# A change to a kernel

A Trainium2 kernel in raw Bass. Each change is traced through the code before it is run; then its result is given, and at the end why.

## The inputs

From the reference program:

~~~python
kernel_name = 'mk_gnn_ffn_d2_gnn_r32_d09f75'
~~~

The reference program's inputs, by name, type and shape:

~~~text
x: float32 [3125, 256]
src: int32 [50000]
dst: int32 [50000]
edge_weight: float32 [50000]
L0_gnn_W1: float32 [256, 256]
L0_gnn_W2: float32 [256, 256]
L0_ffn_gate_w: float32 [256, 8]
L0_ffn_gate_b: float32 [8]
L0_ffn_w1: float32 [8, 256, 1024]
L0_ffn_b1: float32 [8, 1024]
L0_ffn_w2: float32 [8, 1024, 256]
L0_ffn_b2: float32 [8, 256]
L1_gnn_W1: float32 [256, 256]
L1_gnn_a1_src: float32 [4, 64]
L1_gnn_a1_dst: float32 [4, 64]
L1_gnn_b1: float32 [256]
L1_gnn_ln_g: float32 [256]
L1_gnn_ln_b: float32 [256]
L1_gnn_W2: float32 [256, 256]
L1_gnn_a2_src: float32 [1, 256]
L1_gnn_a2_dst: float32 [1, 256]
L1_gnn_b2: float32 [256]
L1_ffn_W_gat: float32 [256, 16]
L1_ffn_att_src: float32 [4, 4]
L1_ffn_att_dst: float32 [4, 4]
L1_ffn_b_gat: float32 [16]
L1_ffn_ln_gamma: float32 [16]
L1_ffn_ln_beta: float32 [16]
L1_ffn_W1: float32 [4, 256, 512]
L1_ffn_b1: float32 [4, 512]
L1_ffn_W2: float32 [4, 512, 256]
L1_ffn_b2: float32 [4, 256]
L1_ffn_edge_index: int32 [2, 32768]
~~~

## The kernel

This version passes the check below. Parts that the changes do not touch are left out, as marked.

~~~python
from contextlib import ExitStack
import concourse.bass as bass
from concourse import mybir
P = 128
D = 256
N = 3125
T = 25
NP_ = T * P
TAIL = N - (T - 1) * P
U = 5
TURNS = T // U
E0 = 50000
B = 7
NBLK = 56
EPAD = NBLK * B * P
ROWE = B * P
DEPTH = 4
AHEAD = 2
NONE = T
VIS = NBLK * T + 4
TURNS2 = NBLK * T // 2 + 1
E1 = 32768
FB = 8
FNBLK = E1 // (FB * P)
NEXP = 8
# ... lines 26 to 40 left out
I32 = mybir.dt.int32
U32 = mybir.dt.uint32
X_ = mybir.AxisListType.X
ds = bass.ds
class Steps:
    def __init__(self, eng, sem, start=0):
        self.eng, self.sem, self.at = eng, sem, start
    def __call__(self, ins):
        ins.then_inc(self.sem, 1)
        self.at = self.at + 1
        self.eng.wait_ge(self.sem, self.at)
# ... lines 52 to 58 left out
        self.nc.clear_and_free_semaphores(self.sems)
        self.nc.all_engine_barrier()
    def sb(self, name, shape, dt=F32):
        return self.ctx.enter_context(self.nc.sbuf_tensor(f"{self.name}_{name}", shape, dt))
    def sem(self, name):
        self.sems.append(self.nc.alloc_semaphore(f"{self.name}_{name}"))
        return self.sems[-1]
class Memory:
    pass
def dup(ap, k):
    p, a = ap.shape
    return ap.rearrange("p (a o) -> p a o", o=1).broadcast_to([p, a, k])
def alloc(nc, ctx, m):
    def sb(name, shape, dt=F32):
        return ctx.enter_context(nc.sbuf_tensor(name, shape, dt))
    m.X = sb("X", [P, T, D])
    m.ACCX = sb("ACC", [P, T + 1, D + GH])
    m.ACC = m.ACCX[:, 0:T, :]
    m.XN = sb("XN", [P, T, D])
    m.iota = sb("iota", [P, NP_ + P])
    m.pcol = sb("pcol", [P, 1])
    m.ident = sb("ident", [P, P])
    m.upper = sb("upper", [P, P])
    m.ones = sb("ones", [P, P])
    m.pen = sb("pen", [P, 1])
    m.own = sb("own", [P, 1])
    m.src = sb("src_t", [P, NBLK, B], U32)
    m.dw = sb("dw_t", [P, NBLK, 2, B])
    m.tiles = sb("tiles", [1, TURNS2], I32)
    m.blocks = sb("blocks", [1, TURNS2], I32)
    m.cum = sb("cum", [1, AHEAD + NBLK], I32)
    m.fsrc = sb("fsrc", [P, FB, FNBLK], U32)
    m.fdst = sb("fdst", [P, FB, FNBLK], U32)
    m.flo = sb("flo", [P, FB, FNBLK])
    m.fhi = sb("fhi", [P, FB, FNBLK])
    m.mean = sb("mean", [P, T])
    m.rstd = sb("rstd", [P, T])
    m.XT = m.XN[:].rearrange("p t d -> p (t d)").rearrange("p (k n) -> p k n", k=2)
    m.vec = sb("vec", [P, 2, D])
    m.gscale = sb("gscale", [P, T])
    m.gidx = sb("gidx", [P, T], U32)
    m.gate = sb("gate", [P, T, KEXP])
    m.EDU = sb("EDU", [P, T, 2 * GH])
    m.EDB = sb("EDB", [P, T + 1, 6 * GH], BF16)
    m.W = {k: sb(f"W_{k}", [P, 2, n]) for k, n in
           (("c1", D), ("c2", D), ("g1", D + 8), ("g2", D + 2), ("gate", 8), ("gat", 24))}
    m.ps = ctx.enter_context(nc.psum_tensor("ps", [P, 8, 512], F32))
def prepare(nc, m, A):
    with Phase(nc, "prep") as f:
        raw = f.sb("raw", [NBLK, 2, ROWE], I32)
        rawf = f.sb("rawf", [NBLK, 3, ROWE])
        fraw = f.sb("fraw", [FNBLK, 2, FB * P], I32)
        frawf = f.sb("frawf", [FNBLK, 4, FB * P])
        bi = f.sb("bi", [NBLK, 2], I32)
        bf = f.sb("bf", [NBLK, 2])
        cnt = f.sb("cnt", [NBLK, 4])
# ... lines 115 to 120 stand in the diff
        s_base = f.sem("base")
        s_vis = f.sem("vis")
        s_r16 = f.sem("r16")
        s_rd = f.sem("rd")
        att = f.sb("att", [P, 4 * D + 32])
        prod = f.sb("prod", [P, 4 * D + 32])
        s_in = f.sem("in")
        s_fill = f.sem("fill")
        s_edge = f.sem("edge")
        s_iota = f.sem("iota")
        s_v = f.sem("v")
        s_tr = f.sem("tr")
        s_cp = f.sem("cp")
        s_row = f.sem("row")
        s_zero = f.sem("zero")
        full = E0 // ROWE
        rest = E0 - full * ROWE
        zrow = 15 * P
        with nc.Block() as block:
            @block.sync
            def _(sp):
                sp.dma_start(m.W["c1"][:], A["L0_gnn_W1"].rearrange("(k p) n -> p k n", p=P)).then_inc(s_in, 16)
                sp.dma_start(m.W["c2"][:], A["L0_gnn_W2"].rearrange("(k p) n -> p k n", p=P)).then_inc(s_in, 16)
                sp.dma_start(m.W["g1"][:, :, 0:D], A["L1_gnn_W1"].rearrange("(k p) n -> p k n", p=P)).then_inc(s_in, 16)
                sp.dma_start(m.W["g2"][:, :, 0:D], A["L1_gnn_W2"].rearrange("(k p) n -> p k n", p=P)).then_inc(s_in, 16)
                sp.dma_start(m.W["gate"][:], A["L0_ffn_gate_w"].rearrange("(k p) n -> p k n", p=P)).then_inc(s_in, 16)
                sp.dma_start(m.W["gat"][:, :, 0:16], A["L1_ffn_W_gat"].rearrange("(k p) n -> p k n", p=P)).then_inc(s_in, 16)
                for k, name in enumerate(("L1_gnn_a1_src", "L1_gnn_a1_dst", "L1_gnn_a2_src", "L1_gnn_a2_dst")):
                    sp.dma_start(att[:, k * D:(k + 1) * D],
                                 A[name].rearrange("a b -> (a b)").partition_broadcast(P)).then_inc(s_in, 16)
                for k, name in enumerate(("L1_ffn_att_src", "L1_ffn_att_dst")):
                    sp.dma_start(att[:, 4 * D + 16 * k:4 * D + 16 * k + 16],
                                 A[name].rearrange("a b -> (a b)").partition_broadcast(P)).then_inc(s_in, 16)
                sp.wait_ge(s_fill, 3)
                for k, name in enumerate(("src", "dst")):
                    sp.dma_start(raw[0:full, k, :], A[name][0:full * ROWE].rearrange("(b e) -> b e", e=ROWE)).then_inc(s_edge, 16)
                    sp.dma_start(raw[full:full + 1, k, 0:rest], A[name][full * ROWE:E0].rearrange("(b e) -> b e", b=1)).then_inc(s_edge, 16)
                sp.dma_start(rawf[0:full, 2, :], A["edge_weight"][0:full * ROWE].rearrange("(b e) -> b e", e=ROWE)).then_inc(s_edge, 16)
                sp.dma_start(rawf[full:full + 1, 2, 0:rest], A["edge_weight"][full * ROWE:E0].rearrange("(b e) -> b e", b=1)).then_inc(s_edge, 16)
                for k in range(2):
                    sp.dma_start(fraw[:, k, :], A["L1_ffn_edge_index"][k].rearrange("(b e) -> b e", e=FB * P)).then_inc(s_edge, 16)
                sp.wait_ge(s_in, 12 * 16)
                sp.wait_ge(s_edge, 8 * 16)
                sp.wait_ge(s_r16, 1)
                sp.dma_start(m.drows[:, :], rows16[:]).then_inc(s_rd, 16)
                sp.wait_ge(s_rd, 16)
            @block.scalar
            def _(act):
                act.wait_ge(s_fill, 4)
                act.dma_start(m.X[:, 0:T - 1, :], A["x"][0:(T - 1) * P, :].rearrange("(t p) d -> p t d", p=P)).then_inc(s_zero, 16)
                act.dma_start(m.X[0:TAIL, T - 1, :], A["x"][(T - 1) * P:N, :]).then_inc(s_zero, 16)
                act.wait_ge(s_fill, 5)
                zero = m.XN[:, 0:15, :]
                for k in range(2):
                    act.dma_start(m.slots[k * zrow:(k + 1) * zrow, :].rearrange("(p a) d -> p a d", p=P), zero).then_inc(s_zero, 16)
                act.dma_start(m.slots[2 * zrow:2 * zrow + P, :], m.XN[:, 0, :]).then_inc(s_zero, 16)
# ... lines 177 to 184 left out
            def _(v):
# ... lines 186 to 190 left out
                step = Steps(v, s_v)
# ... lines 192 to 200 left out
                for k in range(2):
                    for name, heads, base in (("g1", 4, 0), ("g2", 1, 2 * D)):
                        w = m.W[name]
# ... lines 204 to 207 left out
                    for a in range(2):
                        w = m.W["gat"]
                        step(v.tensor_tensor(prod[:, 0:16], w[:, k, 0:16], att[:, 4 * D + 16 * a:4 * D + 16 * a + 16], ALU.mult))
                        step(v.tensor_reduce(w[:, k, 16 + 4 * a:20 + 4 * a],
                                             prod[:, 0:16].rearrange("p (h c) -> p h c", h=4), X_, ALU.add))
                v.wait_ge(s_edge, 8 * 16)
                step(v.tensor_copy(rawf[:, 0:2, :], raw[:]))
                step(v.tensor_reduce(bf[:, 0:1], rawf[:, 1, :], X_, ALU.min))
                step(v.tensor_reduce(bf[:, 1:2], rawf[:, 1, :], X_, ALU.max))
                step(v.tensor_copy(bi[:], bf[:]))
                step(v.tensor_scalar(bi[:], bi[:], 7, None, ALU.logical_shift_right))
                step(v.tensor_copy(bf[:], bi[:]))
                step(v.tensor_copy(frawf[:, 0:2, :], fraw[:]))
                step(v.tensor_scalar(fraw[:, 0, :], fraw[:, 1, :], 7, None, ALU.logical_shift_right))
                step(v.tensor_scalar(fraw[:, 1, :], fraw[:, 1, :], P - 1, None, ALU.bitwise_and))
                step(v.tensor_copy(frawf[:, 2:4, :], fraw[:]))
                v.sem_inc(s_row, 1)
                v.tensor_copy(rows16[:], rawf[:, 1, :]).then_inc(s_r16, 1)
                n = 0
                for k, out in ((0, m.src[:]), (1, m.dw[:, :, 0, :]), (2, m.dw[:, :, 1, :])):
                    n += 1
                    v.wait_ge(s_tr, n)
                    v.tensor_copy(out.rearrange("p b j -> p j b"), m.ps[:, 0, 0:B * NBLK].rearrange("p (j b) -> p j b", j=B)).then_inc(s_cp, 1)
                for k, out in enumerate((m.fsrc, m.fdst, m.fhi, m.flo)):
                    n += 1
                    v.wait_ge(s_tr, n)
                    v.tensor_copy(out[:], m.ps[:, 0, 0:FB * FNBLK].rearrange("p (j b) -> p j b", j=FB)).then_inc(s_cp, 1)
                step(v.tensor_tensor(cnt[:, 0:1], bf[:, 1:2], bf[:, 0:1], ALU.subtract))
                step(v.tensor_scalar(cnt[:, 0:1], cnt[:, 0:1], 1.0, None, ALU.add))
                v.sem_inc(s_base, 1)
                v.wait_ge(s_sum, 1)
                step(v.tensor_copy(cnt[:, 1:2], m.ps[0:NBLK, 1, 0:1]))
                v.sem_inc(s_base, 1)
                step(v.tensor_tensor(cnt[:, 2:3], cnt[:, 1:2], cnt[:, 0:1], ALU.subtract))
                step(v.tensor_tensor(cnt[:, 3:4], bf[:, 0:1], cnt[:, 2:3], ALU.subtract))
                io = m.iota[0:NBLK, 0:VIS]
                step(v.tensor_scalar(inb2[:], io, cnt[:, 1:2], None, ALU.is_lt))
                step(v.scalar_tensor_tensor(out=inb[:], in0=io, scalar=cnt[:, 2:3], in1=inb2[:], op0=ALU.is_ge, op1=ALU.mult))
                v.sem_inc(s_base, 1)
                v.wait_ge(s_sum, 2)
                v.memset(m.cum[:], 0).then_inc(s_vis, 1)
                v.wait_ge(s_vis, 1)
                step(v.tensor_copy(m.cum[:, AHEAD:AHEAD + NBLK], m.ps[0:1, 1, 0:NBLK]))
                for k in range(3):
                    v.wait_ge(s_sum, 3 + k)
                    step(v.tensor_copy(seq[:, k, 1:VIS + 1].rearrange("p (a c) -> p a c", a=3), m.ps[0:1, 2:5, 0:VIS // 3]))
                    v.sem_inc(s_vis, 1)
                tl, bl, on = seq[:, 0, 1:VIS + 1], seq[:, 1, 1:VIS + 1], seq[:, 2, 1:VIS + 1]
                step(v.tensor_tensor(tl, tl, m.iota[0:1, 0:VIS], ALU.add))
                step(v.scalar_tensor_tensor(out=tl, in0=tl, scalar=-float(NONE), in1=on, op0=ALU.add, op1=ALU.mult))
                step(v.tensor_scalar(tl, tl, float(NONE), None, ALU.add))
                step(v.scalar_tensor_tensor(out=bl, in0=bl, scalar=-float(NBLK - 1), in1=on, op0=ALU.add, op1=ALU.mult))
                step(v.tensor_scalar(bl, bl, float(NBLK - 1), None, ALU.add))
                step(v.memset(seq[:, 0, 0:1], float(NONE)))
                def pick(k, at):
                    return seq[:, k, at:at + 2 * TURNS2 - 1:2]
                step(v.scalar_tensor_tensor(out=half[:, 0, :], in0=pick(0, 1), scalar=32.0, in1=pick(0, 0), op0=ALU.mult, op1=ALU.add))
                step(v.scalar_tensor_tensor(out=half[:, 0, :], in0=pick(0, 2), scalar=1024.0, in1=half[:, 0, :], op0=ALU.mult, op1=ALU.add))
# ... lines 266 to 273 stand in the diff
                n = 0
                for k in (0, 1, 2):
                    if n:
                        pe.wait_ge(s_cp, n)
                    for j in range(B):
                        last = pe.transpose(m.ps[:, 0, j * NBLK:(j + 1) * NBLK], rawf[:, k, j * P:(j + 1) * P],
                                            m.ident[0:NBLK, 0:NBLK])
                    last.then_inc(s_tr, 1)
                    n += 1
                for k in range(4):
                    pe.wait_ge(s_cp, n)
                    for j in range(FB):
                        last = pe.transpose(m.ps[:, 0, j * FNBLK:(j + 1) * FNBLK], frawf[:, k, j * P:(j + 1) * P],
                                            m.ident[0:FNBLK, 0:FNBLK])
                    last.then_inc(s_tr, 1)
                    n += 1
                pe.wait_ge(s_base, 1)
                pe.matmul(m.ps[0:NBLK, 1, 0:1], m.upper[0:NBLK, 0:NBLK], cnt[:, 0:1], start=True, stop=True).then_inc(s_sum, 1)
                pe.wait_ge(s_base, 2)
                pe.transpose(m.ps[0:1, 1, 0:NBLK], cnt[:, 1:2], m.ident[0:NBLK, 0:NBLK]).then_inc(s_sum, 1)
                pe.wait_ge(s_base, 3)
                for k, col in enumerate((cnt[:, 3:4], m.pcol[0:NBLK, 0:1], m.ones[0:NBLK, 0:1])):
                    pe.wait_ge(s_vis, k + 1)
                    for a in range(3):
                        last = pe.matmul(m.ps[0:1, 2 + a, 0:VIS // 3], col, inb[:, a * (VIS // 3):(a + 1) * (VIS // 3)],
                                         start=True, stop=True)
                    last.then_inc(s_sum, 1)
def row_moments(nc, m, name, src):
    with Phase(nc, name) as f:
        st = f.sb("st", [P, U, 6])
        mv = f.sb("mv", [P, U, 2])
        s_st = f.sem("st")
        s_mv = f.sem("mv")
        s_cp = f.sem("cp")
        s_v = f.sem("v")
        s_sq = f.sem("sq")
        s_turn = f.sem("turn")
        with nc.Block() as block:
            @block.vector
            def _(v):
                with v.Fori(0, TURNS) as i:
                    for j in range(U):
                        v.bn_stats(st[:, j, :], src[:, ds(U * i + j, 1), :]).then_inc(s_st, 1)
                    v.wait_ge(s_cp, 2 * i)
                    for j in range(U):
                        v.wait_ge(s_st, U * i + j + 1)
                        v.sem_inc(s_turn, 1)
                        v.bn_aggr(mv[:, j, :], st[:, j, :]).then_inc(s_mv, 1)
                    v.wait_ge(s_mv, U * i + U)
                    v.tensor_copy(m.mean[:, ds(U * i, U)], mv[:, :, 0]).then_inc(s_cp, 1)
                    v.tensor_scalar(m.rstd[:, ds(U * i, U)], mv[:, :, 1], EPS, None, ALU.add).then_inc(s_cp, 1)
                v.wait_ge(s_sq, 1)
                v.reciprocal(m.rstd[:], m.rstd[:]).then_inc(s_v, 1)
            @block.scalar
            def _(act):
                act.wait_ge(s_cp, 2 * TURNS)
                act.activation(m.rstd[:], m.rstd[:], ACT.Sqrt).then_inc(s_sq, 1)
def project(nc, m, name, kind, w, cols, heads=0, table=None, vecs=None):
    full = cols + heads
    with Phase(nc, name) as f:
# ... lines 334 to 342 left out
        s_v = f.sem("v")
# ... lines 344 to 347 left out
        with nc.Block() as block:
            @block.sync
            def _(sp):
                if table is not None:
# ... lines 352 to 358 left out
            def _(v):
                step = Steps(v, s_v)
                with v.Fori(0, TURNS) as i:
                    for j in range(U):
# ... lines 363 to 368 left out
                            continue
                        src = m.X[:, ds(t, 1), :] if kind == "ln" else m.ACC[:, ds(t, 1), 0:D]
                        ins = v.tensor_scalar(xs[:, j, :], src, m.mean[:, ds(t, 1)], m.rstd[:, ds(t, 1)],
                                              ALU.subtract, ALU.mult)
                        if kind == "relu":
                            base = 3 * t
                            ins.then_inc(s_v, 1)
                            v.wait_ge(s_v, base + 1)
                            v.tensor_tensor(xs[:, j, :], xs[:, j, :], vecs[0], ALU.mult).then_inc(s_v, 1)
                            v.wait_ge(s_v, base + 2)
                            v.tensor_tensor(xs[:, j, :], xs[:, j, :], vecs[1], ALU.add).then_inc(s_v, 1)
                            v.wait_ge(s_v, base + 3)
                            ins = v.tensor_scalar(xs[:, j, :], xs[:, j, :], 0.0, None, ALU.max)
                        ins.then_inc(s_xs, 1)
            @block.scalar
            def _(act):
                act.sem_inc(s_xt, U)
                act.sem_inc(s_out, U)
                if keep_x:
                    act.sem_inc(s_keep, U)
                with act.Fori(0, TURNS) as i:
                    for j in range(U):
                        t = U * i + j
                        if keep_x:
                            act.wait_ge(s_xs, t + 1)
                            act.copy(m.XN[:, ds(t, 1), :], xs[:, j, :]).then_inc(s_keep, 1)
                        act.wait_ge(s_tr, U + t + 1)
                        act.wait_ge(s_mm, t + 1)
                        pt = p_turn(j).rearrange("p (k n) -> p k n", k=2)
                        if keep_xt:
                            act.copy(m.XT[:, :, ds(P * t, P)], pt)
                        act.copy(xt[:, j, :, :], pt).then_inc(s_xt, 1)
                    for j in range(U):
                        t = U * i + j
                        act.wait_ge(s_mm, U + t + 1)
                        if heads:
                            act.copy(m.EDU[:, ds(t, 1), 0:heads], m.ps[:, j, cols:full])
                        act.copy(m.ACC[:, ds(t, 1), 0:cols], m.ps[:, j, 0:cols]).then_inc(s_out, 1)
            @block.tensor
            def _(pe):
                pe.sem_inc(s_tr, U)
                pe.sem_inc(s_mm, U)
                with pe.Fori(0, TURNS) as i:
                    for j in range(U):
                        t = U * i + j
                        pe.wait_ge(s_xs, t + 1)
                        pe.wait_ge(s_out, t + 1)
                        for k in range(2):
                            ins = pe.transpose(p_turn(j)[:, k * P:(k + 1) * P], xs[:, j, k * P:(k + 1) * P], m.ident[:])
                        ins.then_inc(s_tr, 1)
                    for j in range(U):
                        t = U * i + j
                        pe.wait_ge(s_xt, U + t + 1)
                        for k in range(2):
                            ins = pe.matmul(m.ps[:, j, 0:full], xt[:, j, k, :], w[:, k, 0:full],
# ... lines 424 to 462 stand in the diff
        for q in range(DEPTH):
            pool.wait_ge(s_ix[q], 16 * (i + 1))
            pool.sem_inc(s_turn, 1)
            for j in range(B):
                pool.indirect_dma_start(
                    out=G[:, q, j, :], out_offset=None, in_=table[:, :],
                    in_offset=bass.IndirectOffsetOnAxis(ap=ix[:, q, j:j + 1], axis=0),
                ).then_inc(s_rows[q], 16)
def convolve(nc, m, name, table):
    with Phase(nc, name) as f:
        G = f.sb("G", [P, DEPTH, B, D])
        ix = f.sb("ix", [P, DEPTH, B], U32)
        dw = f.sb("dw", [P, 2, 2, B])
        S = f.sb("S", [P, 2, B, P])
        s_zero = f.sem("zero")
        s_ix = [f.sem(f"ix{q}") for q in range(DEPTH)]
        s_rows = [f.sem(f"rows{q}") for q in range(DEPTH)]
        s_ready = f.sem("ready")
        s_free = f.sem("free")
        s_turn = f.sem("turn")
        s_dw = f.sem("dw")
        s_S = f.sem("S")
        s_mm = f.sem("mm")
        s_add = f.sem("add")
        with nc.Block() as block:
            @block.sync
            def _(sp):
                feed(sp, m, ix, s_ix, s_rows, s_ready, s_mm, s_free)
            @block.gpsimd
            def _(pool):
                gather_rows(pool, G, ix, table, s_ix, s_rows, s_turn)
            @block.vector
            def _(v):
                v.memset(m.ACC[:], 0.0).then_inc(s_zero, 1)
                v.wait_ge(s_zero, 1)
                v.sem_inc(s_add, 1)
                def place(n, p, t, b):
                    if n is not p:
                        v.wait_ge(s_mm, n)
                        v.wait_ge(s_S, n - 1)
                    v.tensor_copy(dw[:, p, :, :], m.dw[:, ds(b, 1), :, :].rearrange("p o a j -> p (o a) j")).then_inc(s_dw, 1)
                    v.wait_ge(s_dw, n + 1)
                    for j in range(B):
                        ins = v.tensor_scalar(S[:, p, j, :], m.iota[:, ds(P * t, P)], dw[:, p, 0, j:j + 1],
                                              dw[:, p, 1, j:j + 1], ALU.is_equal, ALU.mult)
                    ins.then_inc(s_S, 1)
                def add(n, p, t):
                    v.wait_ge(s_mm, n + 2)
                    v.wait_ge(s_add, n + 1)
                    v.tensor_tensor(m.ACCX[:, ds(t, 1), 0:D], m.ACCX[:, ds(t, 1), 0:D],
                                    m.ps[:, p:p + 1, 0:D], ALU.add).then_inc(s_add, 1)
                t, b = visit_turn(nc, v, m, 0)
                place(0, 0, t[1], b[0])
                place(1, 1, t[2], b[1])
                add(0, 0, t[1])
# ... lines 518 to 527 left out
            def _(pe):
                pe.sem_inc(s_mm, 1)
                turns = visit_turns(pe, m)
                with pe.Fori(0, turns) as i:
                    t, b = visit_turn(nc, pe, m, i)
                    for p in range(2):
# ... lines 534 to 536 left out
                        for j in range(B):
                            ins = pe.matmul(m.ps[:, p, 0:D], S[:, p, j, :], G[:, ds(b[p] % DEPTH, 1), j, :],
                                            start=(j == 0), stop=(j == B - 1))
                        ins.then_inc(s_mm, 1)
def self_loops(nc, m, name, hc, H, edu_table, loops):
    with Phase(nc, name) as f:
        es = f.sb("es", [P, T, H])
# ... lines 544 to 547 left out
        s_v = f.sem("v")
# ... lines 549 to 556 left out
        with nc.Block() as block:
            @block.vector
            def _(v):
                step = Steps(v, s_v)
                step(v.tensor_copy(es[:], m.ACC[:, :, hc:hc + H]))
                step(v.tensor_scalar(es[:, T - 1, :], es[:, T - 1, :], m.pen[:, 0:1], None, ALU.add))
                v.tensor_reduce(top[:], es[:].rearrange("p t h -> p h t"), X_, ALU.max).then_inc(s_top, 1)
# ... lines 564 to 568 left out
                if edu_table is None:
                    rest = m.EDU[:, :, 0:2 * H]
                    step(v.tensor_copy(left[:], rest))
                    for k in range(3):
                        part = m.EDB[:, 0:T, 2 * H * k:2 * H * (k + 1)]
                        step(v.tensor_copy(part, left[:]))
                        if k < 2:
                            step(v.tensor_tensor(left[:], left[:], part, ALU.subtract))
# ... lines 577 to 598 left out
            def _(sp):
                sp.wait_ge(s_edu, 1)
                if edu_table is None:
                    return
                sp.dma_start(edu_table.rearrange("(t p) c -> p t c", p=P), m.EDU[:, :, 0:2 * H]).then_inc(s_dma, 16)
                sp.wait_ge(s_dma, 16)
def edge_weights(v, act_sem, exp_sem, step, z, g_es, d_ed, d_bound):
    step(v.tensor_tensor(z, g_es, d_ed, ALU.add))
    step(v.scalar_tensor_tensor(out=z, in0=z, scalar=SLOPE, in1=z, op0=ALU.mult, op1=ALU.max))
    v.tensor_tensor(z, z, d_bound, ALU.subtract).then_inc(act_sem, 1)
def attend(nc, m, name, H, table):
    W = D + H
    with Phase(nc, name) as f:
        G = f.sb("G", [P, DEPTH, B, W])
        ix = f.sb("ix", [P, DEPTH, B], U32)
        rows = f.sb("rows", [P, DEPTH, ROWE], U16)
        M = f.sb("M", [P, 2, B, W])
        S = f.sb("S", [P, 2, B, P])
        ST = f.sb("ST", [P, 2, B, P], BF16)
        tcol = f.sb("tcol", [P, T + 1])
        eb = f.sb("eb", [P, 2, B, 2 * H])
        z = f.sb("z", [P, 2, B, H])
        s_ix = [f.sem(f"ix{q}") for q in range(DEPTH)]
        s_rows = [f.sem(f"rows{q}") for q in range(DEPTH)]
        s_rowsin = [f.sem(f"rowsin{q}") for q in range(DEPTH)]
        s_dready = f.sem("dready")
        s_ready = f.sem("ready")
        s_free = f.sem("free")
        s_turn = f.sem("turn")
        s_col = f.sem("col")
        s_ST = f.sem("ST")
        s_ed = f.sem("ed")
        s_v = f.sem("v")
        s_z = f.sem("z")
        s_w = f.sem("w")
        s_S = f.sem("S")
        s_msg = f.sem("msg")
        s_mm = f.sem("mm")
        s_add = f.sem("add")
        with nc.Block() as block:
            @block.sync
            def _(sp):
                feed(sp, m, ix, s_ix, s_rows, s_ready, s_msg, s_free, rows, s_rowsin, s_dready)
            @block.gpsimd
            def _(pool):
                gather_rows(pool, G, ix, table, s_ix, s_rows, s_turn)
            @block.scalar
            def _(act):
                turns = visit_turns(act, m)
                with act.Fori(0, turns) as i:
                    for p in range(2):
                        n = 2 * i + p
                        act.wait_ge(s_z, n + 1)
                        act.wait_ge(s_mm, n + 1)
                        act.activation(M[:, p, :, D:W], z[:, p, :, :], ACT.Exp).then_inc(s_w, 1)
            @block.vector
            def _(v):
                v.tensor_scalar(tcol[:], m.iota[:, 0:(T + 1) * P:P], m.pcol[:, 0:1], None, ALU.add).then_inc(s_col, 1)
                v.wait_ge(s_col, 1)
                v.sem_inc(s_msg, 1)
# ... lines 659 to 697 stand in the diff
                    v.tensor_tensor(m.ACCX[:, ds(t, 1), 0:W], m.ACCX[:, ds(t, 1), 0:W],
# ... lines 699 to 711 stand in the diff
            def _(pe):
                pe.sem_inc(s_mm, 2)
                def find(n, p, t):
                    pe.wait_ge(s_ST, n + 1)
                    if n is not p:
                        pe.wait_ge(s_v, 4 * n - 7)
                    for j in range(B):
                        ins = pe.matmul(m.ps[:, 2 + p, j * 6 * H:(j + 1) * 6 * H], ST[:, p, j, :],
                                        m.EDB[:, ds(t, 1), 0:6 * H], start=True, stop=True)
                    ins.then_inc(s_ed, 1)
                def sums(n, p):
                    pe.wait_ge(s_S, n + 1)
                    pe.wait_ge(s_msg, n + 2)
                    if n is not p:
                        pe.wait_ge(s_add, n)
                    for j in range(B):
                        ins = pe.matmul(m.ps[:, p, 0:W], S[:, p, j, :], M[:, p, j, :],
                                        start=(j == 0), stop=(j == B - 1))
                    ins.then_inc(s_mm, 1)
# ... lines 731 to 745 stand in the diff
        bias = f.sb("bias", [P, D])
        none = f.sb("none", [P, T, H])
        s_dma = f.sem("dma")
        s_v = f.sem("v")
        with nc.Block() as block:
            @block.sync
            def _(sp):
                sp.dma_start(bias[:], bias_ap.partition_broadcast(P)).then_inc(s_dma, 16)
                sp.wait_ge(s_dma, 16)
            @block.vector
            def _(v):
                step = Steps(v, s_v)
                den = m.ACC[:, :, D:D + H]
                a = m.ACC[:, :, 0:D]
                step(v.tensor_scalar(none[:], den, 0.0, None, ALU.is_equal))
                step(v.tensor_tensor(den, den, none[:], ALU.add))
                step(v.reciprocal(den, den))
                a4 = a.rearrange("p t (h c) -> p t h c", h=H)
                r4 = den.rearrange("p t (h o) -> p t h o", o=1).broadcast_to([P, T, H, D // H])
                step(v.tensor_tensor(a4, a4, r4, ALU.mult))
                v.wait_ge(s_dma, 16)
                step(v.tensor_tensor(a, a, bias[:].rearrange("p (o d) -> p o d", o=1).broadcast_to([P, T, D]), ALU.add))
                if to_x:
                    step(v.tensor_tensor(m.X[:], m.X[:], a, ALU.add))
def route(nc, m, A):
    with Phase(nc, "rt") as f:
        bias = f.sb("bias", [P, NEXP])
        L = f.sb("L", [P, T, NEXP])
        OH = f.sb("OH", [P, T, NEXP])
        tmp = f.sb("tmp", [P, T, NEXP])
        tot = f.sb("tot", [P, T, NEXP])
        top = f.sb("top", [P, T])
        node = f.sb("node", [P, T])
        pos = f.sb("pos", [P, T])
        ex = f.sb("ex", [P, T])
        kept = f.sb("kept", [P, T])
        a = f.sb("a", [P, T])
        idx = f.sb("idx", [P, T], U32)
        s_dma = f.sem("dma")
        s_v = f.sem("v")
        s_io = f.sem("io")
        s_l = f.sem("l")
        s_e = f.sem("e")
        s_oh = f.sem("oh")
        s_mm = f.sem("mm")
        s_idx = f.sem("idx")
        s_put = f.sem("put")
        with nc.Block() as block:
            @block.sync
            def _(sp):
                sp.dma_start(bias[:], A["L0_ffn_gate_b"].partition_broadcast(P)).then_inc(s_dma, 16)
            @block.gpsimd
            def _(pool):
                pool.iota(node[:], [[P, T]], base=NEXP * CAP, channel_multiplier=1,
                          allow_small_or_imprecise_dtypes=True).then_inc(s_io, 1)
                pool.wait_ge(s_idx, 1)
# ... lines 802 to 817 left out
            def _(v):
                step = Steps(v, s_v)
                v.wait_ge(s_dma, 16)
                eb = [P, T, NEXP]
                step(v.tensor_tensor(L[:], m.ACC[:, :, 0:NEXP],
                                     bias[:].rearrange("p (o e) -> p o e", o=1).broadcast_to(eb), ALU.add))
                step(v.tensor_reduce(top[:], L[:], X_, ALU.max))
                step(v.tensor_tensor(OH[:], L[:], dup(top[:], NEXP), ALU.is_equal))
                io8 = m.iota[:, 0:NEXP].rearrange("p (o e) -> p o e", o=1).broadcast_to(eb)
# ... lines 827 to 857 left out
def experts(nc, m, A):
    FT = HID // P
    with Phase(nc, "ex") as f:
# ... lines 861 to 880 left out
        s_turn = f.sem("turn")
# ... lines 882 to 963 left out
def combine(nc, m):
    with Phase(nc, "cb") as f:
        r = f.sb("r", [P, U, D])
        r2 = f.sb("r2", [P, U, D])
        fin = f.sb("fin", [P, U, D], I32)
        s_g = [f.sem(f"g{k}") for k in range(TURNS)]
        s_v = f.sem("v")
        with nc.Block() as block:
# ... lines 972 to 978 left out
            def _(v):
                step = Steps(v, s_v)
# ... lines 981 to 993 left out
def gate_attend(nc, m):
    H, HC = GH, 16
    W = HC + H
    with Phase(nc, "ga") as f:
        G = f.sb("G", [P, 2, FB, W])
# ... lines 999 to 1006 left out
        R = f.sb("R", [P, FB, T, W])
        zz = f.sb("zz", [P, T * W])
        s_stage = f.sem("stage")
        s_rows = [f.sem(f"rows{q}") for q in range(2)]
# ... lines 1011 to 1016 left out
        s_turn = f.sem("turn")
        s_v = f.sem("v")
        s_zero = f.sem("zero")
        s_end = f.sem("end")
        with nc.Block() as block:
            @block.scalar
            def _(act):
# ... lines 1024 to 1029 left out
                def weights(b, q):
                    act.wait_ge(s_z, b + 1)
                    act.activation(G[:, q, :, HC:W], z[:], ACT.Exp).then_inc(s_w, 1)
# ... lines 1033 to 1041 left out
            def _(pool):
                with pool.Fori(0, FNBLK // 2) as i:
                    for q in range(2):
                        pool.wait_ge(s_stage, 4 * (2 * i + q) + 4)
                        pool.sem_inc(s_turn, 1)
                        for j in range(FB):
                            pool.indirect_dma_start(
                                out=G[:, q, j, :], out_offset=None, in_=m.gtable[:, :],
# ... lines 1050 to 1056 left out
            def _(v):
                v.memset(zz[:], 0.0).then_inc(s_zero, 1)
                with v.Fori(0, FNBLK // 2) as i:
                    for q in range(2):
# ... lines 1061 to 1068 left out
                        edge_weights(v, s_z, s_w, Steps(v, s_v, 2 * b), z[:], G[:, q, :, HC:W],
                                     DD[:, q, :, 0:H], DD[:, q, :, H:2 * H])
                        v.wait_ge(s_w, b + 1)
                        g4 = G[:, q, :, 0:HC].rearrange("p j (h c) -> p j h c", h=H)
                        w4 = G[:, q, :, HC:W].rearrange("p j (h o) -> p j h o", o=1).broadcast_to([P, FB, H, HC // H])
                        v.tensor_tensor(g4, g4, w4, ALU.mult).then_inc(s_m, 1)
                        v.wait_ge(s_m, b + 1)
                        v.wait_ge(s_S, 2 * b + 2)
                        for j in range(FB):
                            val = G[:, q, j:j + 1, :].broadcast_to([P, T, W])
                            v.tensor_tensor(R[:, j, :, :], dup(hot[:, j, :], W), val, ALU.mult).then_inc(s_R, 1)
            @block.tensor
            def _(pe):
                pe.sem_inc(s_mm, 2 * FB)
                pe.wait_ge(s_zero, 1)
                pe.matmul(m.ps[:, 0, 0:T * W], zz[:, 0:P], zz[:], start=True, stop=False)
                with pe.Fori(0, FNBLK // 2) as i:
                    for q in range(2):
                        b = 2 * i + q
                        for j in range(FB):
                            pe.wait_ge(s_R, FB * b + j + 1)
                            pe.matmul(m.ps[:, 0, 0:T * W], S[:, j, :], R[:, j, :, :].rearrange("p t w -> p (t w)"),
                                      start=False, stop=False).then_inc(s_mm, 1)
                pe.matmul(m.ps[:, 0, 0:T * W], zz[:, 0:P], zz[:], start=False, stop=True).then_inc(s_end, 1)
        with nc.Block() as block:
            @block.vector
            def _(v):
                a = m.ACC[:, :, 0:W]
                v.tensor_tensor(a, a, m.ps[:, 0, 0:T * W].rearrange("p (t w) -> p t w", w=W), ALU.add).then_inc(s_v, 1)
def gates(nc, m, A):
    C = 16
    with Phase(nc, "gt") as f:
# ... lines 1101 to 1113 left out
        s_v = f.sem("v")
# ... lines 1115 to 1118 left out
        with nc.Block() as block:
# ... lines 1120 to 1130 left out
            def _(v):
                step = Steps(v, s_v)
# ... lines 1133 to 1174 left out
def second_experts(nc, m, A, out):
# ... lines 1176 to 1178 left out
    with Phase(nc, "e2") as f:
# ... lines 1180 to 1196 left out
        s_turn = f.sem("turn")
# ... lines 1198 to 1300 left out
def program(nc, A, out, upto=99):
# ... lines 1302 to 1304 left out
    m.drows = nc.dram_tensor("drows", (NBLK, ROWE), U16).ap()
# ... lines 1306 to 1310 left out
    with ctx:
# ... lines 1312 to 1314 left out
        project(nc, m, "p0", "ln", m.W["c1"], D, table=m.support[0])
        convolve(nc, m, "c0", m.support[0])
        project(nc, m, "p1", "acc", m.W["c2"], D, table=m.support[1])
# ... lines 1318 to 1322 left out
        project(nc, m, "route", "ln", m.W["gate"], NEXP)
# ... lines 1324 to 1330 left out
        project(nc, m, "p2", "ln", m.W["g1"], D + 4, heads=4, table=m.atable[0])
# ... lines 1332 to 1338 left out
        project(nc, m, "p3", "relu", m.W["g2"], D + 1, heads=1, table=m.atable[1],
# ... lines 1340 to 1346 left out
        project(nc, m, "gatep", "ln", m.W["gat"], 20, heads=4, table=m.gtable)
# ... lines 1348 to 1371 left out
~~~

## The check

Each version is built for the chip and then run in the instruction-level simulator with its race detector on. The run must end, and the outputs must be finite and agree with the reference within bounds. A version can fail by a data race, a semaphore race, a deadlock, NaN or inf, wrong values, a read of memory that it has not written, or a refusal by the build. The simulator fills memory that was never written with NaN and refuses most reads of bytes that still belong to an earlier tile.

## Change 1, to the kernel above

~~~diff
--- before.py
+++ after.py
@@ -115,6 +115,7 @@
         inb = f.sb("inb", [NBLK, VIS])
         inb2 = f.sb("inb2", [NBLK, VIS])
         seq = f.sb("seq", [1, 3, VIS + 1])
+        fifth = f.sb("fifth", [1, TURNS2], I32)
         half = f.sb("half", [1, 2, TURNS2])
         rows16 = f.sb("rows16", [NBLK, ROWE], U16)
         s_sum = f.sem("sum")
@@ -266,8 +267,12 @@
                 step(v.scalar_tensor_tensor(out=half[:, 0, :], in0=pick(0, 3), scalar=32768.0, in1=half[:, 0, :], op0=ALU.mult, op1=ALU.add))
                 step(v.scalar_tensor_tensor(out=half[:, 1, :], in0=pick(1, 2), scalar=64.0, in1=pick(1, 1), op0=ALU.mult, op1=ALU.add))
                 step(v.scalar_tensor_tensor(out=half[:, 1, :], in0=pick(1, 3), scalar=4096.0, in1=half[:, 1, :], op0=ALU.mult, op1=ALU.add))
+                step(v.scalar_tensor_tensor(out=half[:, 1, :], in0=pick(1, 4), scalar=262144.0, in1=half[:, 1, :], op0=ALU.mult, op1=ALU.add))
                 step(v.tensor_copy(m.tiles[:], half[:, 0, :]))
                 step(v.tensor_copy(m.blocks[:], half[:, 1, :]))
+                step(v.tensor_copy(fifth[:], pick(0, 4)))
+                step(v.tensor_scalar(fifth[:], fifth[:], 20, None, ALU.logical_shift_left))
+                step(v.tensor_tensor(m.tiles[:], m.tiles[:], fifth[:], ALU.bitwise_or))
             @block.tensor
             def _(pe):
                 pe.wait_ge(s_row, 1)
@@ -424,39 +429,38 @@
                                             start=(k == 0), stop=(k == 1))
                         ins.then_inc(s_mm, 1)
 def visit_turn(nc, eng, m, i):
-    tiles = eng.value_load(m.tiles[0:1, ds(i, 1)], min_val=0, max_val=(1 << 20) - 1)
-    blocks = eng.value_load(m.blocks[0:1, ds(i, 1)], min_val=0, max_val=(1 << 18) - 1)
+    tiles = eng.value_load(m.tiles[0:1, ds(i, 1)], min_val=0, max_val=(1 << 25) - 1)
+    blocks = eng.value_load(m.blocks[0:1, ds(i, 1)], min_val=0, max_val=(1 << 24) - 1)
     def part(packed, k, bits, top):
         return nc.s_assert_within(eng.snap(packed // (1 << bits * k) % (1 << bits)), 0, top,
                                   skip_runtime_bounds_check_because="packed from smaller values")
-    return [part(tiles, k, 5, NONE) for k in range(4)], [part(blocks, k, 6, NBLK - 1) for k in range(3)]
+    return [part(tiles, k, 5, NONE) for k in range(5)], [part(blocks, k, 6, NBLK - 1) for k in range(4)]
 def visit_turns(eng, m):
     total = eng.value_load(m.cum[0:1, AHEAD + NBLK - 1:AHEAD + NBLK], min_val=NBLK, max_val=NBLK * T)
     return eng.snap((total + 1) // 2)
 def feed(sp, m, ix, s_ix, s_rows, s_ready, s_used, s_free, rows=None, s_rowsin=None, s_dready=None):
-    def load(b, q, waits=True):
+    def load(b, turn, q, waits=True):
         if waits:
-            before = sp.value_load(m.cum[0:1, ds(b - AHEAD, 1)], min_val=0, max_val=NBLK * T)
+            before = sp.value_load(m.cum[0:1, ds(b - DEPTH + AHEAD, 1)], min_val=0, max_val=NBLK * T)
             sp.wait_ge(s_used, before + 1)
             sp.sem_inc(s_free, 1)
         sp.dma_start(ix[:, q, :], m.src[:, ds(b, 1), :]).then_inc(s_ix[q], 16)
         if rows is not None:
             sp.dma_start(rows[:, q, :], m.drows[ds(b, 1), :].rearrange("o n -> (o n)").partition_broadcast(P)).then_inc(s_rowsin[q], 16)
-    def passed(turn, q):
-        if rows is not None:
             sp.wait_ge(s_rowsin[q], 16 * (turn + 1))
             sp.sem_inc(s_dready, 1)
+    def passed(turn, q):
         sp.wait_ge(s_rows[q], 16 * B * (turn + 1))
         sp.sem_inc(s_ready, 1)
     for b in range(AHEAD):
-        load(b, b, waits=False)
+        load(b, 0, b, waits=False)
     with sp.Fori(0, NBLK // DEPTH - 1) as i:
         for q in range(DEPTH):
-            load(DEPTH * i + q + AHEAD, (q + AHEAD) % DEPTH)
+            load(DEPTH * i + q + AHEAD, i + (q + AHEAD) // DEPTH, (q + AHEAD) % DEPTH)
             passed(i, q)
     for q in range(DEPTH):
         if q + AHEAD < DEPTH:
-            load(NBLK - DEPTH + q + AHEAD, q + AHEAD)
+            load(NBLK - DEPTH + q + AHEAD, NBLK // DEPTH - 1, q + AHEAD)
         passed(NBLK // DEPTH - 1, q)
 def gather_rows(pool, G, ix, table, s_ix, s_rows, s_turn):
     with pool.Fori(0, NBLK // DEPTH) as i:
@@ -659,39 +663,48 @@
                 v.sem_inc(s_add, 1)
                 def turned(n, p, t, b):
                     v.wait_ge(s_dready, b + 1)
-                    if n is not p:
-                        v.wait_ge(s_ed, n - 1)
                     v.tensor_scalar(ST[:, p, :, :].rearrange("p j e -> p (j e)"),
                                     rows[:, ds(b % DEPTH, 1), :].rearrange("p o e -> p (o e)"),
                                     tcol[:, ds(t, 1)], None, ALU.is_equal).then_inc(s_ST, 1)
-                def visit(n, p, t, b, t_next, b_next, t_last):
-                    q = b % DEPTH
+                def score1(n, p):
                     v.wait_ge(s_ed, n + 1)
                     v.tensor_reduce(eb[:, p, :, :], m.ps[:, 2 + p, 0:B * 6 * H].rearrange("p (j k c) -> p j c k", j=B, k=3),
                                     X_, ALU.add).then_inc(s_v, 1)
+                def score2(n, p, b):
                     v.wait_ge(s_v, 4 * n + 1)
                     v.wait_ge(s_ready, b + 1)
-                    es = G[:, ds(q, 1), :, D:W].rearrange("p o j h -> p (o j) h")
+                    es = G[:, ds(b % DEPTH, 1), :, D:W].rearrange("p o j h -> p (o j) h")
+                    v.tensor_tensor(z[:, p, :, :], es, eb[:, p, :, 0:H], ALU.add).then_inc(s_v, 1)
+                def score3(n, p):
+                    v.wait_ge(s_v, 4 * n + 2)
                     zp = z[:, p, :, :]
-                    v.tensor_tensor(zp, es, eb[:, p, :, 0:H], ALU.add).then_inc(s_v, 1)
-                    v.wait_ge(s_v, 4 * n + 2)
                     v.scalar_tensor_tensor(out=zp, in0=zp, scalar=SLOPE, in1=zp, op0=ALU.mult, op1=ALU.max).then_inc(s_v, 1)
+                def score4(n, p):
                     v.wait_ge(s_v, 4 * n + 3)
+                    zp = z[:, p, :, :]
                     v.tensor_tensor(zp, zp, eb[:, p, :, H:2 * H], ALU.subtract).then_inc(s_v, 1)
+                def score5(n, p):
                     v.wait_ge(s_v, 4 * n + 4)
+                    zp = z[:, p, :, :]
                     v.tensor_scalar(zp, zp, 0.0, None, ALU.min).then_inc(s_z, 1)
-                    turned(n + 1, 1 - p, t_next, b_next)
+                def visit(n, p, t, b, b_next, t_after, b_after, t_last):
+                    score1(n + 1, 1 - p)
                     v.wait_ge(s_mm, n + 1)
                     io = m.iota[:, ds(P * t, P)].rearrange("p (o c) -> p o c", o=1).broadcast_to([P, B, P])
                     dst = m.dw[:, ds(b, 1), 0:1, :].rearrange("p o a j -> p (o a j)")
                     v.tensor_tensor(S[:, p, :, :], io, dup(dst, P), ALU.is_equal).then_inc(s_S, 1)
+                    score2(n + 1, 1 - p, b_next)
+                    turned(n + 2, p, t_after, b_after)
+                    score3(n + 1, 1 - p)
                     v.wait_ge(s_w, n + 1)
-                    g4 = G[:, ds(q, 1), :, 0:D].rearrange("p o j (h c) -> p (o j) h c", h=H)
+                    g4 = G[:, ds(b % DEPTH, 1), :, 0:D].rearrange("p o j (h c) -> p (o j) h c", h=H)
                     m4 = M[:, p, :, 0:D].rearrange("p j (h c) -> p j h c", h=H)
                     w4 = M[:, p, :, D:W].rearrange("p j (h o) -> p j h o", o=1).broadcast_to([P, B, H, D // H])
                     v.tensor_tensor(m4, g4, w4, ALU.mult).then_inc(s_msg, 1)
+                    score4(n + 1, 1 - p)
                     if t_last is not None:
                         add(n - 1, 1 - p, t_last)
+                    score5(n + 1, 1 - p)
                 def add(n, p, t):
                     v.wait_ge(s_mm, n + 3)
                     v.wait_ge(s_add, n + 1)
@@ -699,13 +712,19 @@
                                     m.ps[:, p:p + 1, 0:W], ALU.add).then_inc(s_add, 1)
                 t, b = visit_turn(nc, v, m, 0)
                 turned(0, 0, t[1], b[0])
-                visit(0, 0, t[1], b[0], t[2], b[1], None)
-                visit(1, 1, t[2], b[1], t[3], b[2], t[1])
+                turned(1, 1, t[2], b[1])
+                score1(0, 0)
+                score2(0, 0, b[0])
+                score3(0, 0)
+                score4(0, 0)
+                score5(0, 0)
+                visit(0, 0, t[1], b[0], b[1], t[3], b[2], None)
+                visit(1, 1, t[2], b[1], b[2], t[4], b[3], t[1])
                 turns = visit_turns(v, m)
                 with v.Fori(1, turns) as i:
                     t, b = visit_turn(nc, v, m, i)
-                    visit(2 * i, 0, t[1], b[0], t[2], b[1], t[0])
-                    visit(2 * i + 1, 1, t[2], b[1], t[3], b[2], t[1])
+                    visit(2 * i, 0, t[1], b[0], b[1], t[3], b[2], t[0])
+                    visit(2 * i + 1, 1, t[2], b[1], b[2], t[4], b[3], t[1])
                 t, b = visit_turn(nc, v, m, turns)
                 add(2 * turns - 1, 1, t[0])
             @block.tensor
@@ -731,15 +750,16 @@
                 t, b = visit_turn(nc, pe, m, 0)
                 find(0, 0, t[1])
                 find(1, 1, t[2])
+                find(2, 0, t[3])
                 sums(0, 0)
-                find(2, 0, t[3])
+                find(3, 1, t[4])
                 sums(1, 1)
                 turns = visit_turns(pe, m)
                 with pe.Fori(1, turns) as i:
                     t, b = visit_turn(nc, pe, m, i)
-                    find(2 * i + 1, 1, t[2])
+                    find(2 * i + 2, 0, t[3])
                     sums(2 * i, 0)
-                    find(2 * i + 2, 0, t[3])
+                    find(2 * i + 3, 1, t[4])
                     sums(2 * i + 1, 1)
 def finish_attention(nc, m, name, H, bias_ap, to_x):
     with Phase(nc, name) as f:
~~~

### Trace

1. The hunks, in order.
- `prepare`, buffers: adds `fifth`, `[1, 701]` int32 in SBUF.
- `prepare`, Vector: a fourth block field goes into `half[:, 1, :]`. A fifth tile field is copied to `fifth`, shifted by 20 and OR-ed into `m.tiles`.
- `visit_turn`: limits of 2^25-1 and 2^24-1; returns five tiles and four blocks.
- `feed`: `load` takes `turn`, uses `cum[b - DEPTH + AHEAD]`, and now waits on `s_rowsin` and increments `s_dready`.
- `attend`, Vector: the score chain becomes `score1..5`, run one visit ahead; `turned` runs two ahead without its `s_ed` wait.
- `attend`, Tensor: `find` runs two visits ahead of `sums`. Banks 2 and 3, and `s_ed`, `s_ST`, `s_v`.

2. Do the new `pick` indices stay inside `seq`? `VIS = 1404`, `TURNS2 = 701`, and a row has 1405 elements. `pick(k, 4)` is `4:1405:2`, which is 4..1404, or 701 elements. Entries 1..1404 are written by the copies into `seq[:, k, 1:VIS + 1]`. The shape matches and every byte is written.

3. Is the block packing exact in fp32? The largest value is 55·(262144+4096+64+1) = 14,648,975, below 2^24. The Trainium skill's Vector page makes fp32 integers exact below 2^24, so the step holds. Four tiles take 20 bits. The fifth would pass 2^24, and it is therefore built in integers: 25<<20 plus at most 2^20-1 is below 2^25. Shift and OR are raw-bit operations, exact on the 32-bit lane as the skill's DVE scalar-operand page states. All operands of these two instructions are int32 in SBUF on partition 0, and each is wrapped in `step`, so reads follow completed writes.

4. Is the order of fields right? `seq` holds visit n at n+1. At turn i, `t[0..4]` are visits 2i-1..2i+3 and `b[0..3]` are 2i..2i+3. `visit(2i, ..., b[1], t[3], b[2], t[0])` wants block 2i+1 and visit 2i+2: correct. `visit(2i+1, ..., b[2], t[4], b[3], t[1])` wants 2i+2 and 2i+3: correct. `find(2i+2, 0, t[3])` and `find(2i+3, 1, t[4])` agree.

5. Space. Persistent bytes per partition, with GH = 4 from the four-head gate code: X 25600, ACC 27040, XN 25600, iota 13312, pcol/pen/own 12, three squares 1536, src and dw 4704, tiles and blocks 5608, cum 232, four edge tables 4096, mean/rstd/gscale/gidx 400, vec 2048, EDU 800, EDB 1248, W 8528. That is 120,764. `gate` depends on the left-out KEXP: 200 at two, 800 at eight.
Prep: raw 7168, rawf 10752, fraw 8192, frawf 16384, bi/bf/cnt 32, inb and inb2 11232, seq 16860, half 5608, rows16 1792, att and prod 8448, or 86,468; `fifth` adds 2804. The sum is 210,236 with `gate` 200, or 210,836 with 800. The skill's SBUF page leaves about 208 KiB, 212,992. The margin is about 2 to 2.5 KiB, enough for some hundreds of bytes of padding. It fits on the printed lines.

6. `feed`. With DEPTH 4 and AHEAD 2, `b - DEPTH + AHEAD` equals `b - 2`, the old index: visits through block b-4. The turn is `i + (q + AHEAD) // DEPTH`: i=0, q=2 gives b=4, slot 0, turn 1, wait 32; i=12, q=3 gives b=53, slot 1, turn 13, wait 224. The tail loads 54 and 55 have turn 13 in slots 2 and 3. The counts match, and each slot is waited for before its next DMA, so no two DMAs share a count.

7. Can `feed` and Vector block each other? The order on sync is load(c+2), passed(c), load(c+3), passed(c+1). Take visit n, the last of block c. Before its `s_msg` Vector needs `s_ready >= c+2` at worst (`score2(n+1)`), hence passed(c+1), after load(c+3), which waits for messages of block c-1 only. It also needs `s_dready` for block c+2 at worst, from load(c+2), which waits on block c-2. Both look back to earlier visits. Each block has at least one visit, since `cnt` is max minus min plus 1, so c+2 is the bound. At the start, loads 2 and 3 wait for `s_msg >= 1`, given by `v.sem_inc(s_msg, 1)`. No cycle arises.

8. Tensor against Vector, first trips. The prologue makes ST 0 and 1; `find(0)` and `find(1)` run; `score1(0)` has `s_ed >= 1`. `find(2)` needs `s_ST >= 3` and `s_v >= 1`. In visit 0, `score1(1)` needs `s_ed >= 2`, `s_mm >= 1` is met by the initial 2, then `turned(2)` gives ST 3. `find(2)` runs, then `sums(0)` after S and M. In a middle visit n, `add(n-1)` needs `s_mm >= n+2`, so `sums(n-1)`. That stands behind `find(n+1)`, whose ST came in visit n-1. `find(n+2)` needs `turned(n+2)`, before the message of visit n, and `sums(n)` needs `s_add >= n`, `add(n-2)` from visit n-1. All needs are met earlier.

9. Last trip. With K = 2·turns, the last visit K-1 does `score1(K)` and `turned(K+1)`; Tensor's last finds are K and K+1, needing `s_ST` up to K+2. Turned 0..K+1 makes exactly K+2. `find(K+1)` needs `s_v >= 4K-3`, which `score1(K-1)` supplies. The last `add` waits for `s_mm >= K+2`, all sums. Padding visits use tile 25 and block 55: `tcol` has 26 columns, `EDB` 26 rows, and iota reaches 3328. Slot 3 still holds block 55.

10. The removed wait: may `turned(n+2)` overwrite ST[p] while `find(n)` reads it? Visit n begins with `score1(n + 1, 1 - p)`, whose `v.wait_ge(s_ed, n + 1)` becomes `s_ed >= n+2`. That covers `find(n)` and `find(n+1)`. The order is kept on the same Vector queue.

11. PSUM banks 2 and 3. `find(n+2)` writes the bank `score1(n)` read; `4*(n+2)-7 = 4n+1` is the increment of `score1(n)`. The four `s_v` increments per visit stay contiguous: scores 1 to 4 of n+1 all lie in visit n, and no other instruction in `attend` increments it. `score1(n+1)` reads the other bank. No collision.

12. `z` and `eb`. `score2(n+1)` writes `z[1-p]`, last read by Exp of visit n-1; visit n-1 waited `s_w >= n` before its message, which covers it. `eb[1-p]` was last read by `score4(n-1)`, completed through the `4n+4`-style wait of `score5(n-1)`. Each score stage waits for its predecessor. `score5(n+1)` raises `s_z` to n+2 and Exp of n+1 waits for that. M and S keep `s_mm >= n+1`. G and rows are released by `s_msg`, which follows every read of that visit.

13. `visit_turn` snaps nine values per turn in place of seven. The Trainium skill does not say how many registers exist; the page cannot settle this build risk. The convolve loop's left-out lines receive longer lists, with old indices unchanged.

14. Weighed: no fault is found. The riskiest access is the rewrite of ST[p] by `turned(n+2)` with its own wait gone, closed by `v.wait_ge(s_ed, n + 1)` in `score1(n+1)`. What remains is the narrow prep space and the register count. The forecast is that the version passes.

Verdict before the run: it passes the check (chance of passing: 82 in 100).

### Result

The version passed the check.

## Why change 1 passed

A near version deadlocked:

~~~text
DeadlockException: Deadlock detected!
simulate(): machine quiescent with 5 timeline(s) still parked — deadlock:
  Core 0: DVE waits for SP, SP waits for DVE.
  The program has branches, so an instruction said to be still to come may never run.
  Core 0: DVE is stuck at I-9663 (FusedRegOps, just before kernel.py:667): t2_dready (Sem112) is 2 and must be >= 3. SP I-4590 (EventSemaphore, just after kernel.py:449) adds 1 on each pass of its loop, and SP is stuck in that loop at I-4648; 7 more instructions would add to it.
[cut]
~~~

From that version to this one:

~~~diff
--- before.py
+++ after.py
@@ -440,7 +440,7 @@
     return eng.snap((total + 1) // 2)
 def feed(sp, m, ix, s_ix, s_rows, s_ready, s_used, s_free, rows=None, s_rowsin=None, s_dready=None):
-    def load(b, q, waits=True):
+    def load(b, turn, q, waits=True):
         if waits:
-            before = sp.value_load(m.cum[0:1, ds(b - AHEAD, 1)], min_val=0, max_val=NBLK * T)
+            before = sp.value_load(m.cum[0:1, ds(b - DEPTH + AHEAD, 1)], min_val=0, max_val=NBLK * T)
             sp.wait_ge(s_used, before + 1)
             sp.sem_inc(s_free, 1)
@@ -448,19 +448,18 @@
         if rows is not None:
             sp.dma_start(rows[:, q, :], m.drows[ds(b, 1), :].rearrange("o n -> (o n)").partition_broadcast(P)).then_inc(s_rowsin[q], 16)
-    def passed(turn, q):
-        if rows is not None:
             sp.wait_ge(s_rowsin[q], 16 * (turn + 1))
             sp.sem_inc(s_dready, 1)
+    def passed(turn, q):
         sp.wait_ge(s_rows[q], 16 * B * (turn + 1))
         sp.sem_inc(s_ready, 1)
     for b in range(AHEAD):
-        load(b, b, waits=False)
+        load(b, 0, b, waits=False)
     with sp.Fori(0, NBLK // DEPTH - 1) as i:
         for q in range(DEPTH):
-            load(DEPTH * i + q + AHEAD, (q + AHEAD) % DEPTH)
+            load(DEPTH * i + q + AHEAD, i + (q + AHEAD) // DEPTH, (q + AHEAD) % DEPTH)
             passed(i, q)
     for q in range(DEPTH):
         if q + AHEAD < DEPTH:
-            load(NBLK - DEPTH + q + AHEAD, q + AHEAD)
+            load(NBLK - DEPTH + q + AHEAD, NBLK // DEPTH - 1, q + AHEAD)
         passed(NBLK // DEPTH - 1, q)
 def gather_rows(pool, G, ix, table, s_ix, s_rows, s_turn):
~~~

The easiest place to break is `feed`. At visit n, the last visit of block c, `turned(n + 2, p, t_after, b_after)` stands before that visit's `s_msg` increment. If block c+1 has one visit, `b_after` is c+2, so `v.wait_ge(s_dready, b + 1)` needs c+3.

In the near version that increment sat in `passed(c+2)`, behind `load(c+4)`, whose `sp.wait_ge(s_used, before + 1)` waits for the last message of block c. Vector and sync then wait for each other. The message fits c=0: `t2_dready (Sem112) is 2 and must be >= 3`, with "DVE waits for SP, SP waits for DVE". It does not name SP's semaphore; likely it is `s_used`, here `s_msg`.

The passing version puts `sp.sem_inc(s_dready, 1)` in `load`, right after the slot's `s_rowsin` wait. Block c+2 is announced by `load(c+2)`, which waits only for messages through block c-2. The index edit is neutral: `b - AHEAD` and `b - DEPTH + AHEAD` are both b-2.

The kernel before the change kept `s_dready` in `passed` safely, because its `turned(n + 1, ...)` reached only block c+1, announced by `passed(c+1)` after `load(c+3)`, which waits through block c-1.

The deciding rule comes from the code, and the message agrees.

On a chip. No chip run of this version is shown, and a pass in the simulator leaves that open.

The trace in hindsight. The forecast was right, and step 7 decided it: it set `turned` two visits ahead against the waits of `load(c+2)` and found only earlier blocks.

Step 3 is false in a number: "55·(262144+4096+64+1) = 14,648,975" is 14,646,775, still below 2^24.

Step 5 infers GH from the printed four-head code and leaves KEXP open, as the lines that would set them are not printed; its sums recount correctly. The pass settles its space doubt and step 13's register doubt for this build.

To carry over. When a consumer is moved further ahead in a pipeline, find the feeder's increment that it waits for, and check that no wait ahead of that increment needs work which the consumer does only afterwards; test the case where a block has a single visit.
